# A change to a kernel

A Trainium2 kernel in raw Bass. Each change is traced through the code before it is run; then its result is given, and at the end why.

## The kernel

This version passes the check below.

~~~python
import concourse.bass as bass
from concourse import mybir
from contextlib import ExitStack
def bass_dlrm_forward(
    nc: bass.Bass,
    dense: bass.AP,
    sparse: bass.AP,
    tables: bass.AP,
    w0: bass.AP,
    b0: bass.AP,
    w1: bass.AP,
    b1: bass.AP,
    w2: bass.AP,
    b2: bass.AP,
    wt: bass.AP,
    bt: bass.AP,
    out: bass.AP,
):
    fp32 = mybir.dt.float32
    i32 = mybir.dt.int32
    u32 = mybir.dt.uint32
    ALU = mybir.AluOpType
    ACT = mybir.ActivationFunctionType
    P = 128
    B, ND = dense.shape
    F = sparse.shape[1]
    VOCAB, EMB = tables.shape[1], tables.shape[2]
    H0, H1, H2 = w0.shape[1], w1.shape[1], w2.shape[1]
    NO = wt.shape[1]
    US = 64
    NU = B // US
    NP = NU // 2
    UR = 4
    ROUNDS = NU // UR
    RS = UR * US
    NK = F // 2
    FP = 32
    SQ = P // FP
    NG = US // SQ
    HG = NG // 2
    NS = F // SQ + 1
    CHUNKS = [range(0, 8), range(8, 12), range(12, NK)]
    LAST = len(CHUNKS) - 1
    BANK = [0, 1, 0]
    BY_HAND = [4, 7, 10, 14, 17, 20, 23, 27, 30]
    LOADED = 32
    ROW = EMB * 4
    def col(t, g):
        return SQ * t + g - 2
    def first_slot(g):
        return 0 if col(0, g) > 0 else 1
    sparse_v = sparse.rearrange("(h s t) f -> s h t f", h=2, t=NP)
    out_v = out.rearrange("(m t) o -> m t o", t=NP)
    dense_v = dense.rearrange("(m t) d -> m t d", t=NP)
    tables_v = tables.rearrange("f v e -> (f v) e")
    tables_bytes = tables.rearrange("f v e -> (f v e)").bitcast(mybir.dt.uint8)
    ctx = ExitStack()
    with ctx:
        def sb(name, shape, dt=fp32):
            return ctx.enter_context(nc.sbuf_tensor(name, shape, dt))
        def pb(name, shape, dt=fp32):
            return ctx.enter_context(nc.psum_tensor(name, shape, dt))
        def sem(name):
            return ctx.enter_context(nc.semaphore(name))
        ident = sb("ident", [P, P])
        raw_idx = sb("raw_idx", [P, 2, NP, F], i32)
        wrap = sb("wrap", [P, NU, NK])
        capped = sb("capped", [P, NU, NK])
        wrapped = sb("wrapped", [P, NU, NK])
        field_base = sb("field_base", [P, 1, NK], i32)
        by_hand = sb("by_hand", [P, len(BY_HAND), EMB])
        hand_raw = sb("hand_raw", [NU, US, 2], i32)
        hand_wrap = sb("hand_wrap", [NU, US, 2])
        hand_capped = sb("hand_capped", [NU, US, 2])
        hand_wrapped = sb("hand_wrapped", [NU, US, 2])
        hand_row = sb("hand_row", [NU, US, 2])
        hand_off = sb("hand_off", [NU, 2 * US], u32)
        row_idx = sb("row_idx", [P, NU, NK], u32)
        emb = sb("emb", [P, UR, NK, EMB])
        embT = sb("embT", [P, 2, US, FP])
        gram = sb("gram", [P, 2, NS, P])
        x_sb = sb("x_sb", [P, NP, ND])
        xT = sb("xT", [ND, NP, P])
        w0_sb = sb("w0_sb", [ND, H0])
        w1_sb = sb("w1_sb", [P, H0 // P, H1])
        w2_sb = sb("w2_sb", [P, H1 // P, H2])
        b0_sb = sb("b0_sb", [P, H0 // P])
        b1_sb = sb("b1_sb", [P, H1 // P])
        b2_sb = sb("b2_sb", [H2, 1])
        wd_sb = sb("wd_sb", [H2 + 1, NO])
        w_tri = sb("w_tri", [FP, F - 1, NO])
        w_gram = sb("w_gram", [P, NS, NO])
        h0 = sb("h0", [P, H0 // P, RS])
        h1 = sb("h1", [P, H1 // P, RS])
        h2 = sb("h2", [H2 + 1, RS])
        out_sb = sb("out_sb", [P, 2, NO])
        rowsT_ps = [pb(f"rowsT_ps_{i}", [P, 4, 2, US]) for i in range(2)]
        gram_ps = pb("gram_ps", [P, NG, P])
        mlp_ps = [pb(f"mlp_ps{i}", [P, 512]) for i in range(2)]
        zeros_set = sem("zeros_set")
        ident_ready = sem("ident_ready")
        base_ready = sem("base_ready")
        idx_in = [sem("idx_in_first"), sem("idx_in_rest")]
        idx_step = sem("idx_step")
        idx_ready = sem("idx_ready")
        later_ready = sem("later_ready")
        hand_idx_in = sem("hand_idx_in")
        hand_idx_step = sem("hand_idx_step")
        hand_idx_ready = sem("hand_idx_ready")
        by_hand_in = [sem(f"by_hand_in_{i}") for i in range(len(BY_HAND))]
        tri_zeroed = sem("tri_zeroed")
        consts_set = sem("consts_set")
        x_in = sem("x_in")
        xT_in_psum = sem("xT_in_psum")
        xT_ready = sem("xT_ready")
        mlp_w_in = sem("mlp_w_in")
        tri_in = sem("tri_in")
        w_top_in = sem("w_top_in")
        rows_in = [[sem(f"rows_in_{j}_{c}") for c in range(len(CHUNKS))] for j in range(UR)]
        rowsT_in_psum = [sem(f"rowsT_in_psum_{c}") for c in range(len(CHUNKS))]
        embT_even = [sem(f"embT_even_{c}") for c in range(len(CHUNKS))]
        embT_odd = [sem(f"embT_odd_{c}") for c in range(len(CHUNKS))]
        gram_in_psum = sem("gram_in_psum")
        gram_evac_dve = sem("gram_evac_dve")
        gram_evac_act = sem("gram_evac_act")
        l0_in_psum = sem("l0_in_psum")
        l1_in_psum = sem("l1_in_psum")
        l2_in_psum = sem("l2_in_psum")
        h0_ready = sem("h0_ready")
        h1_ready = sem("h1_ready")
        h2_ready = sem("h2_ready")
        top_in_psum = [sem(f"top_in_psum_{q}") for q in range(2)]
        out_ready = [sem(f"out_ready_{q}") for q in range(2)]
        stored = [sem(f"stored_{q}") for q in range(2)]
        PARTS = [(0, UR), (UR, NU)]
        def tri_row(i):
            return H2 + i * (F - 1) - i * (i - 1) // 2
        def rowsT_evac(copy, c, odd, j):
            ks = CHUNKS[c]
            m = len(ks[odd::2])
            dst = embT[0:EMB, j % 2, :, 0:F].rearrange("p s (k x) -> p k x s", x=2)
            return copy(dst[:, ks.start + odd:ks.stop:2],
                        rowsT_ps[BANK[c]][odd * EMB:(odd + 1) * EMB, 0:m])
        BLOCKS = [(s, g) for s in range(SQ) for g in range(SQ)]
        DVE_BLOCKS, ACT_BLOCKS = BLOCKS[:8], BLOCKS[8:]
        def gram_evac(copy, blocks, j, half):
            q, c0, a0, a1 = j // 2, (j % 2) * US, half * HG, (half + 1) * HG
            for s, g in blocks:
                t0 = first_slot(g)
                src = s * (F - 1) + col(t0, g) - 1
                last = copy(
                    gram[FP * g:FP * (g + 1), q, t0:NS, c0 + a0 * SQ + s:c0 + a1 * SQ:SQ],
                    gram_ps[FP * s:FP * (s + 1), a0:a1, src:src + SQ * (NS - t0 - 1) + 1:SQ].rearrange("p a t -> p t a"))
            return last
        def wait_if_any(eng, semaphore, count):
            if not isinstance(count, int) or count > 0:
                eng.wait_ge(semaphore, count)
        block = ctx.enter_context(nc.Block())
        @block.sync
        def _(sp):
            sp.dma_start(raw_idx[0:US, :, 0:UR // 2, :], sparse_v[:, :, 0:UR // 2, :]).then_inc(idx_in[0], 16)
            for x in range(2):
                sp.dma_start(raw_idx[x * US:(x + 1) * US, :, UR // 2:NP, :], sparse_v[:, :, UR // 2:NP, :]).then_inc(
                    idx_in[1], 16)
            for h in range(2):
                sp.dma_start(hand_raw[h * NP:(h + 1) * NP, :, :], sparse_v[:, h, :, F - 2:F].rearrange(
                    "s t x -> t s x")).then_inc(hand_idx_in, 16)
            sp.dma_start(w1_sb[:, :, :], w1.rearrange("(c p) n -> p c n", p=P)).then_inc(mlp_w_in, 16)
            sp.dma_start(w2_sb[:, :, :], w2.rearrange("(c p) n -> p c n", p=P)).then_inc(mlp_w_in, 16)
            sp.dma_start(wd_sb[0:H2, :], wt[0:H2, :]).then_inc(w_top_in, 16)
            sp.dma_start(wd_sb[H2:H2 + 1, :], bt.rearrange("(a n) -> a n", a=1)).then_inc(w_top_in, 16)
            def fetch_rows(i, first, stop):
                n = BY_HAND[i]
                at = n % 2 * NP + n // 2
                for c0 in range(first, stop, LOADED):
                    _, offs = nc.values_load_multi_w_load_instructions(
                        hand_off[at:at + 1, c0:c0 + LOADED], engines=[sp.engine], min_val=0,
                        max_val=(F * VOCAB - 1) * ROW,
                        skip_runtime_bounds_check_because="DVE has clamped the rows to their tables")
                    for c, off in enumerate(offs, c0):
                        row = c % 2 * US + c // 2
                        sp.dma_start(by_hand[row:row + 1, i, :].bitcast(mybir.dt.uint8),
                                     tables_bytes[bass.ds(off, ROW)].rearrange("(a e) -> a e", a=1)
                                     ).then_inc(by_hand_in[i], 16)
            sp.wait_ge(hand_idx_ready, 1)
            fetch_rows(0, 0, 64)
            sp.wait_ge(tri_zeroed, 1)
            for i in range(F - 1):
                n = F - 1 - i
                sp.dma_start(w_tri[i:i + 1, i:F - 1, :],
                             wt[tri_row(i):tri_row(i) + n, :].rearrange("(a j) n -> a j n", a=1)).then_inc(tri_in, 16)
            sp.wait_ge(tri_in, 16 * (F - 1))
            for g in range(SQ):
                t0 = first_slot(g)
                sp.dma_start(w_gram[FP * g:FP * (g + 1), t0:NS, :],
                             w_tri[:, col(t0, g) - 1:F - 1:SQ, :]).then_inc(w_top_in, 16)
            fetch_rows(0, 64, P)
            for i in range(1, len(BY_HAND)):
                fetch_rows(i, 0, P)
            for q in range(2):
                sp.wait_ge(stored[q], 16 * ROUNDS)
        @block.gpsimd
        def _(pool):
            for x in range(2):
                nc.gpsimd.iota(field_base[x * US:(x + 1) * US, 0, :], pattern=[[2 * VOCAB, NK]],
                               base=x * VOCAB, channel_multiplier=0).then_inc(base_ready, 1)
            pool.wait_ge(base_ready, 2)
            pool.wait_ge(zeros_set, 1)
            nc.gpsimd.affine_select(out=ident[:, :], in_=ident[:, :], pattern=[[-1, P]], base=0,
                                    channel_multiplier=1, compare_op=ALU.not_equal, fill=1.0).then_inc(ident_ready, 1)
            def gather(r, j):
                wait_if_any(pool, rowsT_in_psum[LAST], r * UR + j + 1 - UR)
                if r == 1 and j == 0:
                    pool.wait_ge(later_ready, 1)
                nc.gpsimd.nop(nofuse=True)
                for c, ks in enumerate(CHUNKS):
                    if c == LAST and r * UR + j in BY_HAND:
                        continue
                    for k in ks:
                        nc.gpsimd.indirect_dma_start(
                            emb[:, j, k, :], None, tables_v[:, :],
                            bass.IndirectOffsetOnAxis(ap=row_idx[:, r * UR + j, k:k + 1], axis=0),
                        ).then_inc(rows_in[j][c], 16)
            pool.wait_ge(idx_ready, 1)
            for r in range(ROUNDS):
                for j in range(UR):
                    gather(r, j)
        @block.vector
        def _(dve):
            nc.vector.memset(ident[:, :], 0.0).then_inc(zeros_set, 1)
            nc.vector.memset(w_gram[:, 0, :], 0.0)
            steps = [0]
            for part, (u0, u1) in enumerate(PARTS):
                dve.wait_ge(idx_in[part], 32)
                halves = [(slice(x * US, (x + 1) * US),
                           raw_idx[x * US:(x + 1) * US, :, u0 // 2:u1 // 2, x:F:2].rearrange("s h t k -> s t h k"))
                          for x in range(2)]
                def by_unit(buf, rows):
                    return buf[rows, u0:u1, :].rearrange("s (t h) k -> s t h k", h=2)
                for rows, raw in halves:
                    nc.vector.tensor_scalar(by_unit(wrap, rows), raw, 0.0, float(VOCAB), ALU.is_lt, ALU.mult)
                    last = nc.vector.tensor_scalar(by_unit(capped, rows), raw, float(VOCAB - 1), None, ALU.min)
                last.then_inc(idx_step, 1)
                dve.wait_ge(idx_step, 2 * part + 1)
                nc.vector.tensor_tensor(wrapped[:, u0:u1, :], capped[:, u0:u1, :], wrap[:, u0:u1, :],
                                        ALU.add).then_inc(idx_step, 1)
                dve.wait_ge(idx_step, 2 * part + 2)
                if part == 0:
                    dve.wait_ge(base_ready, 2)
                dst = row_idx[:, u0:u1, :]
                nc.vector.scalar_tensor_tensor(
                    out=dst, in0=wrapped[:, u0:u1, :], scalar=0.0,
                    in1=field_base[:, :, :].to_broadcast([P, u1 - u0, NK]), op0=ALU.max,
                    op1=ALU.add).then_inc(idx_ready if part == 0 else later_ready, 1)
            dve.wait_ge(hand_idx_in, 32)
            nc.vector.tensor_scalar(hand_wrap[:, :, :], hand_raw[:, :, :], 0.0, float(VOCAB), ALU.is_lt, ALU.mult)
            nc.vector.tensor_scalar(hand_capped[:, :, :], hand_raw[:, :, :], float(VOCAB - 1), None,
                                    ALU.min).then_inc(hand_idx_step, 1)
            dve.wait_ge(hand_idx_step, 1)
            nc.vector.tensor_tensor(hand_wrapped[:, :, :], hand_capped[:, :, :], hand_wrap[:, :, :],
                                    ALU.add).then_inc(hand_idx_step, 1)
            dve.wait_ge(hand_idx_step, 2)
            for x in range(2):
                last = nc.vector.tensor_scalar(hand_row[:, :, x], hand_wrapped[:, :, x], 0.0,
                                               float((F - 2 + x) * VOCAB), ALU.max, ALU.add)
            last.then_inc(hand_idx_step, 1)
            dve.wait_ge(hand_idx_step, 3)
            nc.vector.tensor_scalar(hand_off[:, :], hand_row[:, :, :].rearrange("n s x -> n (s x)"), float(ROW),
                                    None, ALU.mult).then_inc(hand_idx_ready, 1)
            nc.vector.memset(embT[:, :, :, :], 0.0)
            nc.vector.memset(gram[:, :, 0, :], 0.0)
            nc.vector.memset(h2[H2:H2 + 1, :], 1.0).then_inc(consts_set, 1)
            nc.vector.memset(w_tri[:, :, :], 0.0).then_inc(tri_zeroed, 1)
            dve.wait_ge(consts_set, 1)
            def embT_evac(r, j):
                n = r * UR + j
                wait_if_any(dve, gram_in_psum, (n - 1) * 2)
                for c in range(len(CHUNKS)):
                    dve.wait_ge(rowsT_in_psum[c], n + 1)
                    rowsT_evac(nc.vector.tensor_copy, c, 0, j).then_inc(embT_even[c], 1)
            def gram_blocks(r, j):
                if j % 2 == 0:
                    wait_if_any(dve, top_in_psum[j // 2], r)
                for half in range(2):
                    dve.wait_ge(gram_in_psum, (r * UR + j) * 2 + half + 1)
                    gram_evac(nc.vector.tensor_copy, DVE_BLOCKS, j, half).then_inc(gram_evac_dve, 1)
            def out_evac(r, q):
                dve.wait_ge(top_in_psum[q], r + 1)
                wait_if_any(dve, stored[q], r * 16)
                nc.vector.tensor_copy(out_sb[:, q, :], mlp_ps[q][:, 0:NO]).then_inc(out_ready[q], 1)
            def vector_round(r, first=False):
                for j in range(UR):
                    embT_evac(r, j)
                    if j == 0 and not first:
                        out_evac(r - 1, 1)
                    if j == 3:
                        out_evac(r, 0)
                    gram_blocks(r, j)
            vector_round(0, first=True)
            for r in range(1, ROUNDS):
                vector_round(r)
            out_evac(ROUNDS - 1, 1)
        @block.scalar
        def _(act):
            act.dma_start(raw_idx[US:P, :, 0:UR // 2, :], sparse_v[:, :, 0:UR // 2, :]).then_inc(idx_in[0], 16)
            act.dma_start(x_sb[:, :, :], dense_v).then_inc(x_in, 16)
            act.dma_start(w0_sb[:, :], w0).then_inc(mlp_w_in, 16)
            with nc.allow_non_contiguous_dma(reason="bias columns"):
                act.dma_start(b0_sb[:, :], b0.rearrange("(c p) -> p c", p=P)).then_inc(mlp_w_in, 16)
                act.dma_start(b1_sb[:, :], b1.rearrange("(c p) -> p c", p=P)).then_inc(mlp_w_in, 16)
                act.dma_start(b2_sb[:, :], b2.rearrange("(p c) -> p c", c=1)).then_inc(mlp_w_in, 16)
            for i in range(4):
                act.wait_ge(xT_in_psum, i + 1)
                nc.scalar.copy(xT[:, 4 * i:4 * i + 4, :], rowsT_ps[i % 2][0:ND, :, :, :]).then_inc(xT_ready, 1)
            act.wait_ge(consts_set, 1)
            act.wait_ge(mlp_w_in, 96)
            def embT_evac(r, j):
                n = r * UR + j
                wait_if_any(act, gram_in_psum, (n - 1) * 2)
                for c in range(len(CHUNKS)):
                    if len(CHUNKS[c]) > 1:
                        act.wait_ge(rowsT_in_psum[c], n + 1)
                        rowsT_evac(nc.scalar.copy, c, 1, j).then_inc(embT_odd[c], 1)
            def gram_blocks(r, j):
                if j % 2 == 0:
                    wait_if_any(act, top_in_psum[j // 2], r)
                for half in range(2):
                    act.wait_ge(gram_in_psum, (r * UR + j) * 2 + half + 1)
                    gram_evac(nc.scalar.copy, ACT_BLOCKS, j, half).then_inc(gram_evac_act, 1)
            def l0_evac(r):
                for half in range(2):
                    act.wait_ge(l0_in_psum, r * 2 + half + 1)
                    for m in range(2):
                        c = 2 * half + m
                        last = nc.scalar.activation(h0[:, c, :], mlp_ps[half][:, m * RS:(m + 1) * RS], ACT.Relu,
                                                    bias=b0_sb[:, c:c + 1])
                last.then_inc(h0_ready, 1)
            def l1_evac(r):
                act.wait_ge(l1_in_psum, r + 1)
                for m in range(2):
                    last = nc.scalar.activation(h1[:, m, :], mlp_ps[0][:, m * RS:(m + 1) * RS], ACT.Relu,
                                                bias=b1_sb[:, m:m + 1])
                last.then_inc(h1_ready, 1)
            def l2_evac(r):
                act.wait_ge(l2_in_psum, r + 1)
                nc.scalar.activation(h2[0:H2, :], mlp_ps[1][0:H2, 0:RS], ACT.Relu,
                                     bias=b2_sb[:, 0:1]).then_inc(h2_ready, 1)
            def store(r, q):
                act.wait_ge(out_ready[q], r + 1)
                act.dma_start(out_v[:, bass.ds(r * 2 + q, 1), :], out_sb[:, q:q + 1, :]).then_inc(stored[q], 16)
            def scalar_round(r, first=False):
                embT_evac(r, 0)
                if not first:
                    store(r - 1, 0)
                gram_blocks(r, 0)
                embT_evac(r, 1)
                if not first:
                    store(r - 1, 1)
                l0_evac(r)
                gram_blocks(r, 1)
                l1_evac(r)
                embT_evac(r, 2)
                l2_evac(r)
                gram_blocks(r, 2)
                embT_evac(r, 3)
                gram_blocks(r, 3)
            scalar_round(0, first=True)
            for r in range(1, ROUNDS):
                scalar_round(r)
            store(ROUNDS - 1, 0)
            store(ROUNDS - 1, 1)
        @block.tensor
        def _(pe):
            pe.wait_ge(ident_ready, 1)
            pe.wait_ge(x_in, 16)
            for t in range(NP):
                i, u = t // 4, t % 4
                if u == 0 and i >= 2:
                    pe.wait_ge(xT_ready, i - 1)
                last = nc.tensor.transpose(rowsT_ps[i % 2][0:ND, u, :, :], x_sb[:, t, :], ident[:, :])
                if u == 3:
                    last.then_inc(xT_in_psum, 1)
            pe.wait_ge(xT_ready, 4)
            pe.wait_ge(mlp_w_in, 96)
            pe.wait_ge(consts_set, 1)
            def mlp_l0(r):
                for half in range(2):
                    wait_if_any(pe, out_ready[half], r)
                    nc.tensor.nop(nofuse=True)
                    for m in range(2):
                        c = 2 * half + m
                        last = nc.tensor.matmul(mlp_ps[half][:, m * RS:(m + 1) * RS], w0_sb[:, c * P:(c + 1) * P],
                                                xT[:, bass.ds(r * 2, 2), :], start=True, stop=True)
                    last.then_inc(l0_in_psum, 1)
            def mlp_l1(r):
                pe.wait_ge(h0_ready, r + 1)
                for m in range(2):
                    for c in range(H0 // P):
                        last = nc.tensor.matmul(mlp_ps[0][:, m * RS:(m + 1) * RS], w1_sb[:, c, m * P:(m + 1) * P],
                                                h0[:, c, :], start=(c == 0), stop=(c == H0 // P - 1))
                last.then_inc(l1_in_psum, 1)
            def mlp_l2(r):
                pe.wait_ge(h1_ready, r + 1)
                for c in range(H1 // P):
                    last = nc.tensor.matmul(mlp_ps[1][0:H2, 0:RS], w2_sb[:, c, :], h1[:, c, :],
                                            start=(c == 0), stop=(c == H1 // P - 1))
                last.then_inc(l2_in_psum, 1)
            def transposes(r, j, chunks=range(len(CHUNKS))):
                n = r * UR + j
                for c in chunks:
                    ks = CHUNKS[c]
                    own = c == LAST and n in BY_HAND
                    if own:
                        pe.wait_ge(by_hand_in[BY_HAND.index(n)], 16 * P)
                    else:
                        earlier = sum(m in BY_HAND for m in range(j, n, UR)) if c == LAST else 0
                        pe.wait_ge(rows_in[j][c], (r + 1 - earlier) * (16 * len(ks)))
                    if c == LAST:
                        pe.wait_ge(embT_even[0], n + 1)
                        pe.wait_ge(embT_odd[0], n + 1)
                    else:
                        wait_if_any(pe, embT_even[c], n)
                        wait_if_any(pe, embT_odd[c], n)
                        if c == 0:
                            wait_if_any(pe, embT_even[LAST], n)
                    if len(ks) == 1:
                        nc.tensor.nop(nofuse=True)
                    for k in ks[::2]:
                        m = min(2, ks.stop - k)
                        last = nc.tensor.transpose(rowsT_ps[BANK[c]][0:m * EMB, (k - ks.start) // 2, :, :],
                                                   by_hand[:, BY_HAND.index(n), :] if own else emb[:, j, k:k + m, :],
                                                   ident[:, :])
                    last.then_inc(rowsT_in_psum[c], 1)
            def gram_products(r, j):
                n = r * UR + j
                pe.wait_ge(embT_even[LAST], n + 1)
                pe.wait_ge(embT_odd[LAST - 1], n + 1)
                for half in range(2):
                    wait_if_any(pe, gram_evac_dve, (n - 1) * 2 + half + 1)
                    wait_if_any(pe, gram_evac_act, (n - 1) * 2 + half + 1)
                    for a in range(half * HG, (half + 1) * HG):
                        samples = embT[:, j % 2, a * SQ:(a + 1) * SQ, :]
                        last = nc.tensor.matmul(gram_ps[:, a, 0:SQ * (F - 1)], samples.rearrange("p s f -> p (s f)"),
                                                samples[:, :, 1:F], start=True, stop=True)
                    last.then_inc(gram_in_psum, 1)
            def top(r, q, slots=range(NS)):
                if slots.start == 0:
                    pe.wait_ge(h2_ready, r + 1)
                    nc.tensor.matmul(mlp_ps[q][:, 0:NO], h2[:, q * P:(q + 1) * P], wd_sb[:, :],
                                     start=True, stop=False)
                    pe.wait_ge(gram_evac_dve, (r * UR + 2 * q + 2) * 2)
                    pe.wait_ge(gram_evac_act, (r * UR + 2 * q + 2) * 2)
                for t in slots:
                    last = nc.tensor.matmul(mlp_ps[q][:, 0:NO], gram[:, q, t, :], w_gram[:, t, :],
                                            start=False, stop=(t == NS - 1))
                if slots.stop == NS:
                    last.then_inc(top_in_psum[q], 1)
            def tensor_round(r, first=False):
                transposes(r, 0)
                if not first:
                    top(r - 1, 1)
                gram_products(r, 0)
                transposes(r, 1)
                mlp_l0(r)
                gram_products(r, 1)
                mlp_l1(r)
                transposes(r, 2)
                mlp_l2(r)
                gram_products(r, 2)
                if first:
                    pe.wait_ge(w_top_in, 96)
                    pe.wait_ge(tri_zeroed, 1)
                if r == ROUNDS - 1:
                    top(r, 0)
                    transposes(r, 3)
                else:
                    transposes(r, 3, range(1))
                    top(r, 0, range(0, 3))
                    transposes(r, 3, range(1, 2))
                    top(r, 0, range(3, NS))
                    transposes(r, 3, range(2, 3))
                gram_products(r, 3)
            tensor_round(0, first=True)
            for r in range(1, ROUNDS):
                tensor_round(r)
            top(ROUNDS - 1, 1)
_INS = ['r_dense_features', 'r_sparse_features', 'L0_rec_tables', 'L0_rec_W0', 'L0_rec_b0', 'L0_rec_W1',
        'L0_rec_b1', 'L0_rec_W2', 'L0_rec_b2', 'L0_rec_Wt', 'L0_rec_bt']
_OUTS = [((2048, 256), 'float32')]
def kernel(**inputs):
    import numpy as _np
    import concourse.bacc as _bacc
    from concourse import mybir as _mybir
    from concourse.bass_utils import run_bass_kernel_spmd as _run
    nc = _bacc.Bacc("TRN2", target_bir_lowering=False, num_devices=1)
    arrays, args = {}, []
    for name in _INS:
        a = _np.ascontiguousarray(inputs[name])
        arrays[f"in_{name}_dram"] = a
        args.append(nc.dram_tensor(f"in_{name}_dram", a.shape, _mybir.dt.from_np(a.dtype), kind="ExternalInput").ap())
    for i, (shape, dtype) in enumerate(_OUTS):
        dt = _mybir.dt.from_np(_np.dtype(dtype))
        args.append(nc.dram_tensor(f"out_{i}_dram", shape, dt, kind="ExternalOutput").ap())
    bass_dlrm_forward(nc, *args)
    r = _run(nc, [arrays], core_ids=[0])
    got = tuple(r.results[0][f"out_{i}_dram"] for i in range(len(_OUTS)))
    return got[0]
~~~

## The check

Each version is built for the chip and then run in the instruction-level simulator with its race detector on. The run must end, and the outputs must be finite and agree with the reference within bounds. A version can fail by a data race, a semaphore race, a deadlock, NaN or inf, wrong values, a read of memory that it has not written, or a refusal by the build. The simulator fills memory that was never written with NaN and refuses most reads of bytes that still belong to an earlier tile.

## Change 1, to the kernel above

~~~diff
--- before.py
+++ after.py
@@ -45,6 +45,7 @@
     BY_HAND = [4, 7, 10, 14, 17, 20, 23, 27, 30]
     LOADED = 32
     ROW = EMB * 4
+    SPARE = [5, 4]
     def col(t, g):
         return SQ * t + g - 2
     def first_slot(g):
@@ -290,10 +291,12 @@
                 nc.vector.tensor_copy(out_sb[:, q, :], mlp_ps[q][:, 0:NO]).then_inc(out_ready[q], 1)
             def vector_round(r, first=False):
                 for j in range(UR):
+                    if r == ROUNDS - 1 and j == 3:
+                        out_evac(r, 0)
                     embT_evac(r, j)
                     if j == 0 and not first:
                         out_evac(r - 1, 1)
-                    if j == 3:
+                    if r < ROUNDS - 1 and j == 3:
                         out_evac(r, 0)
                     gram_blocks(r, j)
             vector_round(0, first=True)
@@ -443,6 +446,10 @@
                         last = nc.tensor.matmul(gram_ps[:, a, 0:SQ * (F - 1)], samples.rearrange("p s f -> p (s f)"),
                                                 samples[:, :, 1:F], start=True, stop=True)
                     last.then_inc(gram_in_psum, 1)
+            def spare(n):
+                pe.wait_ge(out_ready[0], ROUNDS)
+                for _ in range(n):
+                    nc.tensor.matmul(mlp_ps[0][:, 0:NO], ident[:, :], w_gram[:, 0, :], start=True, stop=True)
             def top(r, q, slots=range(NS)):
                 if slots.start == 0:
                     pe.wait_ge(h2_ready, r + 1)
@@ -472,7 +479,9 @@
                     pe.wait_ge(tri_zeroed, 1)
                 if r == ROUNDS - 1:
                     top(r, 0)
-                    transposes(r, 3)
+                    transposes(r, 3, range(1))
+                    spare(SPARE[0])
+                    transposes(r, 3, range(1, len(CHUNKS)))
                 else:
                     transposes(r, 3, range(1))
                     top(r, 0, range(0, 3))
@@ -483,6 +492,7 @@
             tensor_round(0, first=True)
             for r in range(1, ROUNDS):
                 tensor_round(r)
+            spare(SPARE[1])
             top(ROUNDS - 1, 1)
 _INS = ['r_dense_features', 'r_sparse_features', 'L0_rec_tables', 'L0_rec_W0', 'L0_rec_b0', 'L0_rec_W1',
         'L0_rec_b1', 'L0_rec_W2', 'L0_rec_b2', 'L0_rec_Wt', 'L0_rec_bt']
~~~

### Trace

1. The diff, hunk by hunk.
 - Hunk 1 adds `SPARE = [5, 4]`, a Python list.
 - Hunk 2, DVE: in the last round at j == 3, `out_evac(r, 0)` moves ahead of `embT_evac(r, 3)`. It touches `mlp_ps[0]`, `out_sb[:, 0]`, `top_in_psum[0]`, `stored[0]`, `out_ready[0]`.
 - Hunk 3, PE: a new helper `spare(n)` waits on `out_ready[0]` and writes `mlp_ps[0][:, 0:NO]` from `ident` and `w_gram[:, 0, :]`.
 - Hunk 4, PE: in the last round `transposes(r, 3)` is split into chunk 0, then `spare(5)`, then chunks 1 and 2.
 - Hunk 5, PE: `spare(4)` before the last `top(ROUNDS - 1, 1)`.

2. Constants. The output is (2048, 256), so B = 2048, NO = 256, NU = 32, ROUNDS = 8, NP = 16. The last round is r = 7, and its fourth unit is n = 31. `CHUNKS` has three entries, so LAST = 2, and `BANK = [0, 1, 0]`. With `hand_raw` taking two fields and `by_hand` one pair per unit, the last chunk has one pair, so NK = 13, F = 26 and NS = 26 // 4 + 1 = 7.

3. Hunk 2, order of the DVE. For r = 0..6 the first new test is false, and `if r < ROUNDS - 1 and j == 3` keeps the old place. For r = 7 the first test is true once, the second is false. So `out_evac(7, 0)` is emitted exactly once, and `out_ready[0]` still ends at 8. A dropped or doubled increment is excluded.

4. Can `out_evac(7, 0)` be met at its new place? It waits `top_in_psum[0] >= 8` and `stored[0] >= 112`. The seventh store into `stored[0]` is `store(6, 0)`, which ACT issues in `scalar_round(7)` right after `embT_evac(7, 0)`, long before. The eighth `top_in_psum[0]` comes from the last matmul of `top(7, 0)`, which the PE issues before any `transposes(7, 3)`. `top(7, 0)` needs `h2_ready >= 8` (ACT `l2_evac(7)`, after `embT_evac(7, 2)`) and `gram_evac_dve`, `gram_evac_act` at (28 + 2) * 2 = 60. Those 60 come from units 0 to 29, that is up to `gram_blocks(7, 1)` on each engine, and the DVE has passed it before j == 3. The DVE also runs `gram_blocks(7, 2)` first; it needs `gram_in_psum >= 62`, from `gram_products(7, 2)`, which the PE issues before `top(7, 0)`, and `top_in_psum[1] >= 7`, from `top(6, 1)` early in round 7. No wait here depends on unit 31.

5. Does `spare(5)` close a cycle? The PE stands at `pe.wait_ge(out_ready[0], ROUNDS)` with chunk 0 of unit 31 issued and chunks 1 and 2 not issued. Had the DVE run `embT_evac(7, 3)` first, it would wait `rowsT_in_psum[1] >= 32` for a chunk the PE has not issued, and both would stop. Hunk 2 puts `out_evac(7, 0)` ahead of that wait, so by step 4 the eighth `out_ready[0]` arrives with no help from chunks 1 and 2. The ACT meanwhile may sit in `embT_evac(7, 3)` waiting for chunk 1, but everything the DVE needs from it was issued earlier. The suspected cycle is broken by the line `if r == ROUNDS - 1 and j == 3:`.

6. The wait of chunk 0, n = 31: `embT_even[0] >= 31`, `embT_odd[0] >= 31`, `embT_even[2] >= 31`. Those come from units 0 to 30, all evacuated in `embT_evac(7, 2)` or before. `rows_in[3][0] >= 8 * 16 * 8` comes from the gather, whose own wait is `rowsT_in_psum[2] >= 28`; that is unit 27. These are met.

7. Chunks 1 and 2 after the spare. Chunk 2 shares bank 0 with chunk 0 and waits `embT_even[0] >= 32` and `embT_odd[0] >= 32`. The DVE evacuates chunk 0 right after `out_evac`, and the ACT does after `gram_blocks(7, 2)`. The guards live inside the loop over `chunks`, so splitting it loses none. `n = 31` is not in `BY_HAND`; for j = 3 the earlier hand units are 7, 23 and 27, so the wait is (8 - 3) * 16 = 80 as in an unsplit call.

8. Is the `mlp_ps[0]` write ordered against every reader? The last accesses of that bank are: ACT `l0_evac(7)` and `l1_evac(7)` reads, PE `top(7, 0)` writes, and the DVE copy in `out_evac(7, 0)`. The DVE copy carries the increment `.then_inc(out_ready[q], 1)`, and only the eighth increment meets the wait for 8, so the spare write follows the copy's completion. The ACT reads precede: `h1_ready >= 8` gated `mlp_l2(7)` on the PE, ahead in program order. The Trainium skill's PSUM page says two engines in one bank and quadrant at once raise a collision, ACT or VectorE reads included; here no other engine touches the bank afterwards. `store` reads `out_sb`, never PSUM.

9. Is an accumulation group broken? The PSUM page says `start`-type matmuls clear written bits over a whole bank and the quadrants written. The spare matmuls cover `mlp_ps[0]`, one [128, 512] fp32 tensor of 2 KiB, a bank of its own: two `rowsT_ps` banks, four for `gram_ps` (16 * 128 * 4 = 8 KiB), two for the mlp make eight. `top(7, 0)` has closed with `stop=(t == NS - 1)` before the first spare. `top(7, 1)` accumulates in `mlp_ps[1]`, and starts after the second spare. Nothing after reads `mlp_ps[0]`, so the garbage product never reaches an output.

10. Operands. `ident[:, :]` is [128, 128] fp32 as stationary; `w_gram[:, 0, :]` is [128, 256] moving; the output is [128, 256] fp32, 1 KiB, inside a bank and under 512 columns. Both inputs are SBUF, the output PSUM, legal for TensorE.

11. Are all bytes of `w_gram[:, 0, :]` written? `memset(w_gram[:, 0, :], 0.0)` covers all 128 partitions of slot 0. `first_slot(g)` is 0 only for g = 3 (col = 1), so partitions 96 to 127 are overwritten by DMA from `w_tri[:, 0:25:4]`, seven columns for seven slots; `w_tri` is zeroed whole beforehand. The PE has waited `w_top_in >= 96` (two weight loads and four `w_gram` loads, 6 * 16, so the full count) and `tri_zeroed >= 1` in round 0. The `tri_zeroed` increment is on a later DVE memset, which comes after the `w_gram` memset and further DVE work including `consts_set` waited on by the PE. `top` at t = 0 reads this same slot under those waits. `ident` is covered by `ident_ready`. No NaN source.

12. Semaphore use. `out_ready[0]` gains a third place that waits, on the PE, with no new increment and no clear. The DVE alone increments it, in queue order, and 8 is its final value. The second `spare(4)` finds it already 8. A semaphore race is not present.

13. End of kernel. After `spare(4)`, `top(7, 1)` waits `gram_evac_* >= 64`, then raises `top_in_psum[1]` to 8; the DVE's final `out_evac(7, 1)` and the two stores follow, and SP waits `stored[q] >= 128`. Those counts are unaltered.

14. Weighing. The riskiest access is the `spare` write into `mlp_ps[0]` while the DVE could be reading it, closed by `pe.wait_ge(out_ready[0], ROUNDS)`; the riskiest wait is the same line, closed by the move of `out_evac(7, 0)` ahead of `embT_evac(7, 3)`. The extra matmuls look meant to keep the PE busy over a gap, and their results are never used. No fault was found, so the forecast is a pass.

Verdict before the run: it passes the check (chance of passing: 95 in 100).

### Result

The version passed the check. It also gave the right result on a Trainium2 chip.

## Why change 1 passed

A near version deadlocked:

~~~text
DeadlockException: Deadlock detected!
simulate(): machine quiescent with 39 timeline(s) still parked — deadlock:
  core 0 I-3586: parked on SemWait { wait: SyncWait { sync_type: semaphore, id: 162, ant_name: Some("stored_0"), wait_mode: sem_ge_imm, wait_value: Some(128), wait_reg: None }, receive_overhead_ns: 0 }
  core 0 I-5748: parked on SemWait { wait: SyncWait { sync_type: semaphore, id: 141, ant_name: Some("rowsT_in_psum_1"), wait_mode: sem_ge_imm, wait_value: Some(32), wait_reg: None }, receive_overhead_ns: 7 }
[cut]
~~~

From that version to this one:

~~~diff
--- before.py
+++ after.py
@@ -292,8 +292,10 @@
             def vector_round(r, first=False):
                 for j in range(UR):
+                    if r == ROUNDS - 1 and j == 3:
+                        out_evac(r, 0)
                     embT_evac(r, j)
                     if j == 0 and not first:
                         out_evac(r - 1, 1)
-                    if j == 3:
+                    if r < ROUNDS - 1 and j == 3:
                         out_evac(r, 0)
                     gram_blocks(r, j)
~~~

The easiest place to break was the new PE wait `pe.wait_ge(out_ready[0], ROUNDS)` in `spare`. In the last round it stands after chunk 0 of unit 31 and before chunks 1 and 2. The eighth `out_ready[0]` comes only from `out_evac(7, 0)` on the DVE. That needs `top_in_psum[0]` at 8, from `top(7, 0)`, issued before unit 31's transposes, and `stored[0]` at 112, from seven earlier stores. Placed before `embT_evac(7, 3)` by `if r == ROUNDS - 1 and j == 3:`, it needs nothing from chunks 1 and 2.

The near version keeps `if j == 3:` after `embT_evac(r, j)`. There the DVE waits for `rowsT_in_psum[1]` at 32 before it can raise `out_ready[0]`, while the PE waits for `out_ready[0]` before it issues that chunk. The message shows I-5748 parked on `rowsT_in_psum_1` at 32. It is the DVE's wait or ACT's: by the code both stop there, and the message names no engine. I-3586, on `stored_0` at 128, is the first of SP's two closing waits, a consequence. The PE's line is not among those printed.

The rule comes from the code: each engine meets its waits in program order, so a wait must not stand before work that its own signal needs. The same wait also orders the spare write to `mlp_ps[0]` behind the DVE's read.

The trace in hindsight. The forecast was right. Step 5 decided it: it describes the cycle that the near version met, at `rowsT_in_psum[1]` 32, and names the line that breaks it. Recounted: (28 + 2) * 2 = 60, (8 - 3) * 16 = 80, 6 * 16 = 96, and two, four and two PSUM banks make eight. Step 2 infers F = 26 from the one-pair last chunk, since the input shapes are not printed. The pass settles the doubts of steps 4 to 7 on the deadlock, and those of steps 8 and 11 for the simulator; the chip run gave the right result as well. That the spare matmuls keep the PE busy, offered in step 14, is an unmeasured purpose.

To carry over. When a wait is added on one engine between two parts of work that another engine consumes in order, check that the awaited signal is raised before the consumer's first wait on the later part, and move that producer ahead if it is not.
